# A change to a kernel

A Trainium2 kernel in Tile for eight cores. Each change is traced through the code before it is run; then its result is given, and at the end why.

## The inputs

From the reference program:

~~~python
kernel_name = 'mk_seq_preln_d1_jaxref_r8_61f6dc'
_drawn_inputs = setup_float32
def setup_float32(seed: int=0):
    np.random.seed(seed)
    _w = jnp.asarray
    def _L0_attn_setup():
        import jax, jax.numpy as jnp
        import numpy as np
        N_HEADS = 16
        HEAD_DIM = 64
        ROPE_THETA = 10000.0
        EPS = 1e-06
        def _rmsnorm(x, w):
            rms = jnp.sqrt(jnp.mean(jnp.square(x), axis=-1, keepdims=True) + EPS)
            return x / rms * w
        def _rope(x, cos, sin):
            x1, x2 = jnp.split(x, 2, axis=-1)
            return jnp.concatenate([x1 * cos - x2 * sin, x1 * sin + x2 * cos], axis=-1)
        key = jax.random.key(0)
        ks = jax.random.split(key, 3)
        B, T, C = (2, 256, 128)
        x = jax.random.normal(ks[0], (B, T, C), dtype=jnp.float32)
        wqkv = jax.random.normal(ks[1], (3 * N_HEADS * HEAD_DIM, C), dtype=jnp.float32) * C ** (-0.5)
        wo = jax.random.normal(ks[2], (C, N_HEADS * HEAD_DIM), dtype=jnp.float32) * (N_HEADS * HEAD_DIM) ** (-0.5)
        q_norm_w = jnp.ones((HEAD_DIM,), dtype=jnp.float32)
        k_norm_w = jnp.ones((HEAD_DIM,), dtype=jnp.float32)
        return {'x': x, 'wqkv': wqkv, 'wo': wo, 'q_norm_w': q_norm_w, 'k_norm_w': k_norm_w}
    _L0_attn_in = _L0_attn_setup()
    def _L0_ffn_setup():
        import math
        import jax, jax.numpy as jnp
        import numpy as np
        NUM_EXPERTS = 16
        TOP_K = 2
        CAPACITY_FACTOR = 1.25
        key = jax.random.key(0)
        k1, k2, k3, k4 = jax.random.split(key, 4)
        d, dff, E = (128, 512, NUM_EXPERTS)
        x = jax.random.normal(k1, (4, 256, d), dtype=jnp.float32)
        router_w = jax.random.normal(k2, (E, d), dtype=jnp.float32) * d ** (-0.5)
        router_b = jnp.zeros((E,), dtype=jnp.float32)
        w1 = jax.random.normal(k3, (E, d, dff), dtype=jnp.float32) * 0.02
        b1 = jnp.zeros((E, dff), dtype=jnp.float32)
        w2 = jax.random.normal(k4, (E, dff, d), dtype=jnp.float32) * 0.02
        b2 = jnp.zeros((E, d), dtype=jnp.float32)
        return {'x': x, 'router_w': router_w, 'router_b': router_b, 'w1': w1, 'b1': b1, 'w2': w2, 'b2': b2}
    _L0_ffn_in = _L0_ffn_setup()
    _d = {'L0_attn_x': _L0_attn_in['x'], 'L0_attn_wqkv': _L0_attn_in['wqkv'], 'L0_attn_wo': _L0_attn_in['wo'], 'L0_attn_q_norm_w': _L0_attn_in['q_norm_w'], 'L0_attn_k_norm_w': _L0_attn_in['k_norm_w'], 'L0_ffn_router_w': _L0_ffn_in['router_w'], 'L0_ffn_router_b': _L0_ffn_in['router_b'], 'L0_ffn_w1': _L0_ffn_in['w1'], 'L0_ffn_b1': _L0_ffn_in['b1'], 'L0_ffn_w2': _L0_ffn_in['w2'], 'L0_ffn_b2': _L0_ffn_in['b2']}
    _x0 = _d['L0_attn_x']
    _d['L0_attn_x'] = jax.random.normal(jax.random.fold_in(jax.random.key(0), 1), (8, 512, 128), dtype=_x0.dtype)
    del _x0
    return _d
def setup_float32(seed=0):
    import zlib
    import numpy as np
    out = dict(_drawn_inputs(seed))
    spreads = {'L0_attn_q_norm_w': (1.0, 0.2),
     'L0_attn_k_norm_w': (1.0, 0.2),
     'L0_ffn_router_b': (0.0, 0.294),
     'L0_ffn_b1': (0.0, 0.455),
     'L0_ffn_b2': (0.0, 0.1)}
    factors = {}
    for name, (base, spread) in spreads.items():
        noise = np.random.default_rng([zlib.crc32(name.encode()), seed]).standard_normal(out[name].shape)
        drawn = base * np.exp(spread * noise) if base else spread * noise
        out[name] = jnp.asarray(drawn.astype(out[name].dtype))
    for name, factor in factors.items():
        out[name] = (out[name] * factor).astype(out[name].dtype)
    return out
def setup_inputs():
    return {k: jnp.asarray(v).astype(jnp.bfloat16) for k, v in setup_float32(0).items()}
~~~

## The kernel

This version passes the check below.

~~~python
import numpy as np
import ml_dtypes
import concourse.bass as bass
import concourse.tile as tile
from concourse import mybir
BF = mybir.dt.bfloat16
F32 = mybir.dt.float32
I32 = mybir.dt.int32
ALU = mybir.AluOpType
ACTF = mybir.ActivationFunctionType
AX = mybir.AxisListType
T, C, H, D, E, F = 512, 128, 16, 64, 16, 512
NT = T // 128
CAP = 640
LIMIT = 60.0
def input_shard_spec():
    return {"L0_attn_x": (("core_a", "core_b", "hbm"), None, None)}
def _consts():
    p = np.arange(128)
    ident = np.eye(128)
    blk = (p[:, None] // 32 == p[None, :] // 32) / 64.0
    tri = (p[None, :] >= p[:, None]).astype(np.float64)
    su = (p[:, None] < p[None, :]).astype(np.float64)
    ones = np.ones((128, 128))
    ind = (p[:, None] // 32 == np.arange(4)[None, :]) / 64.0
    pad = np.zeros((128, 4))
    io = np.broadcast_to(np.repeat(np.where(p < BS, 1.0 + p, -0.5), 4)[None, :], (128, 512))
    bd = p[:, None] == np.arange(512)[None, :] // 128
    inv = 1.0 / 10000.0 ** (np.arange(0, 64, 2, dtype=np.float32) / 64)
    fr = np.arange(T, dtype=np.float32)[None, :] * inv[p % 32][:, None]
    allc = np.concatenate([ident, blk, tri, su, ones, ind, pad, np.cos(fr), np.sin(fr), io, bd], 1)
    return allc.astype(ml_dtypes.bfloat16)
ND = 2
BS = 128
NI = 2
NTH = 512 // BS - 1
NOV = 1024 // (BS + 1)
BM = ()
AORDER = (
    "fl0 flP fl1 Pj.0.1.0 fl2 tab.2:P tab.3:V Pj.0.0.1 Pc.0.1.0:A tab.1:V Pc.0.0.1:A Pj.0.1.1 tab.0:V Pj.0.0.0 "
    "Pc.0.1.1:A fl3 fl4 Pc.0.0.0:V sq.0.1:A TQ.1 tb.0:P TQc.1:V TQ.2 sq.0.0:V Pj.1.0.0 TQc.2:A Pc.1.0.0:V Pj.1.1.0 "
    "td.0 Pj.1.1.1 te.0:P Pc.1.1.0:A Pc.1.1.1:A ta.0 ssq.0.1 sq.1.1:A tb.1:V ssq.0.0 te.1:V ln.0.1 fb.0:P fa.0:V "
    "ln.0.0 Pj.1.0.1 rr.0 Pj.2.0.1 Pc.1.0.1:V Pc.2.0.1:V Pj.2.0.0 sq.1.0:A Pc.2.0.0:V Pj.2.1.1 Pc.2.1.1:A RB.0 "
    "ssq.1.0 sq.2.0:A td.1 ssq.1.1 ta.1 fa.1:P ln.1.0 RA.0 ln.1.1 Pj.2.1.0 rr.1 fb.1:V sc.0.0.0 Pc.2.1.0:V TQ.3 "
    "sc.0.1.0 ex.0.0.0 TQc.3:V tb.2:P tv.0 sq.2.1:V Pj.3.1.0 ex.0.1.0 sc.0.2.1 Pc.3.1.0:V ex.0.2.1 sc.0.2.0 td.2 "
    "ssq.2.0 tvc.0:A RB.1 te.2:P ex.0.2.0 sc.0.3.1 ssq.2.1 ex.0.3.1 RA.1 dB.1 ln.2.0 sc.0.1.1 ta.2 dA.1 ln.2.1 "
    "sc.0.0.1 ex.0.1.1 fb.2:V Pj.3.0.0 sel.0.2 Pj.3.1.1 Pc.3.0.0:A fa.2:V sc.0.3.0 sel.0.1 Pc.3.1.1:A Pj.3.0.1 rr.2 "
    "te.3:P vp.0.2 Pc.3.0.1:V sq.3.1:V vp.0.1 ex.0.3.0 ex.0.0.1 sc.1.3.1 sq.3.0:V vc.0.1:V ex.1.3.1 sel.0.3 "
    "sc.1.2.0 vc.0.2:A sc.1.3.0 td.3 ssq.3.1 sel.0.0 ex.1.3.0 ex.1.2.0 RB.2 ssq.3.0 sel.1.3 ln.3.1 fa.3:V dB.2 "
    "sc.1.0.1 tb.3:P ln.3.0 sc.1.1.1 RA.2 vp.0.0 ex.1.0.1 vp.0.3 vc.0.0:V dA.2 rr.3 vc.0.3:V sc.1.0.0 pv.0.2 ta.3 "
    "ex.1.1.1 pv.0.3 RB.3 fb.3:P ex.1.0.0 tv.1 nm.0.1 sc.1.1.0 two.0 ex.1.1.0 sc.1.2.1 twoc.0:V pv.0.0 pv.0.1 dB.3 "
    "tvc.1:V ex.1.2.1 sc.2.0.0 sel.1.1 nm.0.0 vp.1.0 ex.2.0.0 sc.2.0.1 sel.1.0 vp.1.2 vc.1.0:V sel.1.2 pv.1.0 "
    "vc.1.2:A sc.2.1.0 RA.3 pt.0.0 ex.2.0.1 two.1 ptc.0.0:V pv.1.1 dA.3 twoc.1:V vp.1.1 ex.2.1.0 nm.1.0 sel.2.0 "
    "sc.2.1.1 vp.1.3 ex.2.1.1 sc.2.2.0 vc.1.1:V pv.1.2 ex.2.2.0 sel.2.1 vc.1.3:V sc.2.3.0 pv.1.3 ex.2.3.0 sc.2.3.1 "
    "sc.2.2.1 nm.1.1 pt.0.1 ex.2.3.1 pt.1.0 ex.2.2.1 sel.2.3 sc.3.0.0 ptc.0.1:A ptc.1.0:V ul pv.2.0 sel.2.2 pv.2.1 "
    "ex.3.0.0 sc.3.1.1 nm.2.0 tsm.0 pt.1.1 ex.3.1.1 sc.3.0.1 ptc.1.1:V pv.2.2 ex.3.0.1 tsmc.0 sc.3.1.0 pv.2.3 "
    "ex.3.1.0 sel.3.0 sc.3.2.1 pt.2.0 nm.2.1 ex.3.2.1 tsm.1 sc.3.3.0 sel.3.1 ex.3.3.0 sc.3.2.0 ptc.2.0:V pv.3.0 "
    "pv.3.1 ex.3.2.0 tsmc.1 sc.3.3.1 pt.2.1 nm.3.0 ex.3.3.1 sel.3.2 wo.0 ptc.2.1:A sel.3.3 pv.3.2 pv.3.3 pt.3.0 "
    "nm.3.1 wo.1 ptc.3.0:A rs pt.3.1 ptc.3.1:V wo.2 "
)
ORDER = (
    "lgh xlP up.1.0 xlc up.0.0 gu.1.0 up.1.2 lgl gu.1.2 wm lg up.1.3 wm max gu.0.0 lsh mask gu.1.3 up.1.1 wm tot pc fa pre "
    "up.0.1 th cnt gu.1.1 fav up.0.2 pos gA fb gu.0.2 dn.1.0 slot dn.1.1 fbv gu.0.1 slP S.6 dn.1.2 slc:A dn.1.3 S.9 "
    "G.6 S.12 do.1:A up.0.3 xg.6:V G.9 S.0 gu.0.3 U.6 xg.9:V G.0 S.13 ge.6 U.9 gB.0 dn.0.0 xg.0:V dn.0.1 gB.1 "
    "dn.0.2 S.5 ge.9 dn.0.3 gB.2 S.10 G.5 G.13 gB.3 xg.5:V U.0 do.0:A gB.4 xg.13:V G.10 gB.5 D.9 S.1 ge.0 U.13 "
    "xg.10:V G.1 gB.6 S.11 gB.8 U.10 xg.1:V yb.9:A G.11 acc.0 S.8 ge.13 D.0 xg.11:V G.8 gB.7 U.11 S.2 gTP S.4 "
    "xg.8:A yb.0:A U.1 ge.11 S.3 G.2 gTc:V D.13 D.6 xg.2:V yb.13:V acc.1 gs.2 ge.10 fbw yb.6:V fc D.11 S.7 b2 gsc.2 "
    "fcv yb.11:A G.3 ge.1 U.2 xg.3:V G.7 D.10 sp.9:V fd xg.7:A sp.8:V yb.10:A ge.2 D.1 fdv U.8 gs.0 ge.8 G.4 gsc.0 "
    "U.7 S.15 gs.1 xg.4:V ge.7 sp.3:V G.15 sp.10:V D.8 xg.15:V U.3 gsc.1 S.14 yb.8:A G.12 ge.3 sp.0:V U.15 G.14 "
    "xg.12:V sp.6:V C.0 gs.3 xg.14:V ge.15 sp.7:V U.12 sp.5:V U.14 gsc.3 sp.4:V C.6 ge.12 sp.12:V C.8 U.4 sp.11:V "
    "C.9 sp.2:V C.11 ge.14 sp.13:V U.5 sp.1:V C.13 yb.1:V tr.14 ge.4 D.12 sp.14:V D.14 C.1 yb.12:V yb.14:V tr.15 "
    "ge.5 D.3 sp.15:V C.14 D.15 yb.3:V C.12 yb.15:A D.5 C.3 yb.5:A D.4 D.7 yb.4:A C.15 yb.7:A C.4 C.7 D.2 C.5 "
    "yb.2:A C.10 C.2 "
)
def _fconsts():
    p = np.arange(128)
    thr = np.where(p[:, None] < ND, 1e9, BS * np.arange(1.0, NTH + 1)[None, :])
    return np.concatenate([thr, np.broadcast_to(np.arange(NOV)[None, :], (128, NOV)), p[:, None], np.where(p < BS, 1.0 + p, -0.5)[:, None]], 1).astype(np.float32)
def kernel(tc: tile.TileContext, ins: dict, outs: list) -> None:
    nc = tc.nc
    x, wqkv, wo = ins["L0_attn_x"], ins["L0_attn_wqkv"], ins["L0_attn_wo"]
    qw, kw = ins["L0_attn_q_norm_w"], ins["L0_attn_k_norm_w"]
    rw, rb = ins["L0_ffn_router_w"], ins["L0_ffn_router_b"]
    w1, b1, w2, b2 = ins["L0_ffn_w1"], ins["L0_ffn_b1"], ins["L0_ffn_w2"], ins["L0_ffn_b2"]
    out = outs[0]
    cb_d = nc.inline_tensor(_consts(), name="kconst_bf")
    rm_d = nc.inline_tensor(np.tril(np.ones((8, 8), np.float32), -1), name="kconst_rank")
    fc_d = nc.inline_tensor(_fconsts(), name="kconst_f32")
    from contextlib import ExitStack
    ET = mybir.EngineType
    with ExitStack() as st:
        cp = st.enter_context(tc.sbuf_pool(name="const", bufs=1))
        wks = ExitStack()
        wk = wks.enter_context(tc.sbuf_pool(name="work", bufs=2))
        st.enter_context(tc.manual_schedule(engines={ET.PE, ET.Activation, ET.DVE, ET.Pool}))
        ps = ExitStack()
        ps_s = ps.enter_context(tc.psum_pool(name="ps_s", bufs=2))
        ps_o = ps.enter_context(tc.psum_pool(name="ps_o", bufs=1))
        ps_m = ps.enter_context(tc.psum_pool(name="ps_m", bufs=2))
        V, S, P, X = nc.vector, nc.scalar, nc.gpsimd, nc.tensor
        zt = cp.tile([128, 512], BF, name="zt")
        V.memset(zt[:], 0.0)
        def warm(n):
            pw = ps_m.tile([128, 512], F32, name="m")
            for _ in range(n):
                X.matmul(pw[:], zt[:, 0:128], zt[:], start=True, stop=True)
        warm(8)
        xs = cp.tile([128, NT, C], BF, name="xs")
        nc.sync.dma_start(out=xs[:], in_=x.rearrange("b (p j) c -> p (b j) c", j=NT))
        wrow = cp.tile([4, 32], BF, name="wrow")
        S.dma_start(out=wrow[0:2, :], in_=qw.rearrange("(h i) -> h i", h=2))
        S.dma_start(out=wrow[2:4, :], in_=kw.rearrange("(h i) -> h i", h=2))
        S.preload_act_table_set("natural_log_exp_and_others")
        cb = cp.tile([128, 648], BF, name="cb")
        nc.sync.dma_start(out=cb[:], in_=cb_d[:, 0:648])
        wqk = cp.tile([128, 2, 8, C], BF, name="wqk")
        def load_qk(lo, hi):
            for n in range(2):
                nc.sync.dma_start(out=wqk[:, n, lo:hi], in_=wqkv[1024 * n + 128 * lo:1024 * n + 128 * hi, :].rearrange("(m p) c -> p m c", p=128))
        load_qk(0, 2)
        cs = cp.tile([128, 1024], BF, name="cs")
        nc.sync.dma_start(out=cs[:], in_=cb_d[:, 648:648 + 1024])
        wvs = cp.tile([128, 8, C], BF, name="wvs")
        nc.sync.dma_start(out=wvs[:], in_=wqkv[2048:3072, :].rearrange("(n p) c -> p n c", p=128))
        load_qk(2, 8)
        wosb = cp.tile([128, 8, 128], BF, name="wosb")
        nc.sync.dma_start(out=wosb[:], in_=wo.rearrange("c (n e) -> c n e", e=128))
        b1sb = cp.tile([64, 128], BF, name="b1sb")
        nc.sync.dma_start(out=b1sb[:], in_=b1.rearrange("e (k f) -> (e k) f", f=128))
        fc = cp.tile([128, NTH + NOV + 2], F32, name="fc")
        nc.sync.dma_start(out=fc[:], in_=fc_d[:, :])
        io = cp.tile([128, 512], BF, name="io")
        nc.sync.dma_start(out=io[:], in_=cb_d[:, 1672:2184])
        kbd = cp.tile([4, 512], BF, name="kbd")
        nc.sync.dma_start(out=kbd[:], in_=cb_d[0:4, 2184:2696])
        b1r = cp.tile([4, E, 128], BF, name="b1r")
        nc.sync.dma_start(out=b1r[:], in_=b1.rearrange("e (k f) -> k e f", f=128))
        thr, iov, icol, ipl = fc[:, 0:NTH], fc[:, NTH:NTH + NOV], fc[:, NTH + NOV:NTH + NOV + 1], fc[:, NTH + NOV + 1:NTH + NOV + 2]
        rwsb = cp.tile([16, C], BF, name="rwsb")
        nc.sync.dma_start(out=rwsb[:], in_=rw[:, :])
        rbs = cp.tile([128, E], BF, name="rbs")
        nc.sync.dma_start(out=rbs[:], in_=rb.rearrange("(o e) -> o e", o=1).broadcast_to([128, E]))
        b2sb = cp.tile([16, 128], BF, name="b2sb")
        nc.sync.dma_start(out=b2sb[:], in_=b2[:, :])
        w1sb = cp.tile([128, E, F], BF, name="w1sb")
        w2sb = cp.tile([128, E, 4, C], BF, name="w2sb")
        def load_w(q):
            nc.sync.dma_start(out=w1sb[:, 4 * q:4 * q + 4], in_=w1.rearrange("e d f -> d e f")[:, 4 * q:4 * q + 4])
            nc.sync.dma_start(out=w2sb[:, 4 * q:4 * q + 4], in_=w2.rearrange("e (k p) d -> p e k d", p=128)[:, 4 * q:4 * q + 4])
        load_w(0)
        ident, blk, tri, su, ones = (cb[:, 128 * i:128 * i + 128] for i in range(5))
        cos, sin = cs[:, 0:512], cs[:, 512:1024]
        pid = nc.gpsimd.partition_id()
        rmask = cp.tile([128, 8], F32, name="rmask")
        nc.gpsimd.dma_start(out=rmask[:], in_=rm_d[bass.ds(pid, 1), :].broadcast_to([128, 8]))
        va = cp.tile([128, NT, H, 65], BF, name="va")
        P.memset(va[:, :, :, 64:65], 1.0)
        st6 = wk.tile([128, NT, 6], F32, name="l1st")
        mv = wk.tile([128, NT, 2], F32, name="l1mv")
        rs = wk.tile([128, NT], F32, name="l1rs")
        for t in range(NT):
            V.bn_stats(out=st6[:, t, :], in_=xs[:, t, :])
        for t in range(NT):
            V.bn_aggr(out=mv[:, t, :], in_=st6[:, t, :])
        S.activation(out=rs[:], in_=mv[:, :, 1], func=ACTF.Ln, bias=1e-5)
        S.activation(out=rs[:], in_=rs[:], func=ACTF.Exp, scale=-0.5)
        wexp = cp.tile([4, 4, 32], BF, name="wexp")
        V.tensor_copy(wexp[:], wrow[:].unsqueeze(1).broadcast_to([4, 4, 32]))
        wf = cp.tile([128, 4], F32, name="wf")
        pr = ps_m.tile([128, 4], F32, name="m")
        X.matmul(pr[:], wexp[:].rearrange("k j i -> k (j i)"), ident[0:4, 0:4], start=True, stop=True)
        xn = cp.tile([128, NT, C], BF, name="xn")
        for t in range(NT):
            (V if t < 3 else P).tensor_scalar(out=xn[:, t, :], in0=xs[:, t, :], scalar1=mv[:, t, 0:1], scalar2=rs[:, t:t + 1], op0=ALU.subtract, op1=ALU.mult)
        S.copy(wf[:], pr[:])
        tab = cp.tile([128, 4, 2, 512], BF, name="tab")
        def table(eng, i):
            tr, hf = ((cos, 0), (sin, 1), (sin, 0), (cos, 1))[i]
            for n in range(2):
                eng.tensor_scalar(out=tab[:, i, n, :], in0=tr, scalar1=wf[:, 2 * n + hf:2 * n + hf + 1], scalar2=0.125 if n == 0 else 1.0, op0=ALU.mult, op1=ALU.mult)
        wqT = cp.tile([128, 4, 2, 2, 128], BF, name="wqT")
        def by_half(cp_, g, pw):
            cp_(wqT[:, g].rearrange("c n h (j i) -> c n h j i", i=32), pw[:].rearrange("c (n j h i) -> c n h j i", n=2, j=4, h=2))
        def trans_qk(g, evac):
            pw = ps_m.tile([128, 512], BF, name="m")
            for n in range(4):
                X.transpose(pw[:, 128 * n:128 * n + 128], wqk[:, n // 2, 2 * g + n % 2, :], ident)
            by_half(evac, g, pw)
        xT = cp.tile([128, T], BF, name="xT")
        pt = ps_m.tile([128, 512], BF, name="m")
        for t in range(NT):
            X.transpose(pt[:, 128 * t:128 * t + 128], xn[:, t, :], ident)
        V.tensor_copy(xT[:].rearrange("c (p j) -> c j p", j=NT), pt[:].rearrange("c (j p) -> c j p", j=NT))
        trans_qk(0, S.copy)
        wvT = cp.tile([128, 1024], BF, name="wvT")
        woT = cp.tile([128, 8, 128], BF, name="woT")
        rwT = cp.tile([128, 16], BF, name="rwT")
        b1T = cp.tile([128, 64], F32, name="b1T")
        oT = cp.tile([128, 8, T], BF, name="oT")
        RAa = cp.tile([128, 4, 2, 512], BF, name="RAa")
        RBa = cp.tile([128, 4, 2, 512], BF, name="RBa")
        am, amx = cp.tile([4, 1], BF, name="am"), cp.tile([1, 4], F32, name="amx")
        bq, bd2, flag = cp.tile([1, 2], F32, name="bq"), cp.tile([1, 1], F32, name="bd2"), cp.tile([1, 1], I32, name="flag")
        offs = [0, 512, 896, 1152]
        Y = {}
        def wt(nm_, g, shape, dt=BF):
            if (nm_, g) not in Y:
                Y[nm_, g] = wk.tile(shape, dt, name=nm_)
            return Y[nm_, g]
        def mtile(k_, shape, dt):
            Y[k_] = ps_m.tile(shape, dt, name="m")
            return Y[k_]
        def cpy(eng, out_, in_):
            (S.copy if eng == "A" else V.tensor_copy)(out_, in_)
        def four_t(k_, srcs):
            pw = mtile(k_, [128, 512], BF)
            for n in range(4):
                X.transpose(pw[:, 128 * n:128 * n + 128], srcs[n], ident)
        def a_tab(eng, i):
            table(V if eng == "V" else P, i)
        def a_TQ(g):
            four_t(("TQ", g), [wqk[:, n // 2, 2 * g + n % 2, :] for n in range(4)])
        def a_TQc(eng, g):
            by_half(S.copy if eng == "A" else V.tensor_copy, g, Y["TQ", g])
        def a_Pj(g, hf, n):
            X.matmul(mtile(("Pj", g, hf, n), [128, 512], F32)[:], wqT[:, g, n, hf, :], xT[:], start=True, stop=True)
        def a_Pc(eng, g, hf, n):
            cpy(eng, wt("qk%d" % hf, g, [128, 2, 512])[:, n, :], Y["Pj", g, hf, n][:])
        def a_sq(eng, g, hf):
            o_, i_ = wt("sq%d" % hf, g, [128, 2, 512]), Y["qk%d" % hf, g]
            if eng == "A":
                S.activation(out=o_[:], in_=i_[:], func=ACTF.Square)
            else:
                V.tensor_mul(o_[:], i_[:], i_[:])
        def rot(eng, nm_, g, hf, i):
            (V if eng == "V" else P).tensor_mul(wt(nm_, g, [128, 2, 512])[:], Y["qk%d" % hf, g][:], tab[:, i])
        def a_ta(g):
            rot("V", "ta", g, 0, 0)
        def a_tb(eng, g):
            rot(eng, "tb", g, 1, 1)
        def a_td(g):
            rot("V", "td", g, 0, 2)
        def a_te(eng, g):
            rot(eng, "te", g, 1, 3)
        def a_fa(eng, g):
            (V if eng == "V" else P).tensor_add(Y["td", g][:], Y["td", g][:], Y["te", g][:])
        def a_fb(eng, g):
            (V if eng == "V" else P).tensor_sub(Y["ta", g][:], Y["ta", g][:], Y["tb", g][:])
        def a_ssq(g, n):
            ps_ = mtile(("ssq", g, n), [128, 512], F32)
            for hf in range(2):
                X.matmul(ps_[:], blk, Y["sq%d" % hf, g][:, n, :], start=hf == 0, stop=hf == 1)
        def a_ln(g, n):
            S.activation(out=wt("ln", g, [128, 2, 512], F32)[:, n, :], in_=Y["ssq", g, n][:], func=ACTF.Ln, bias=1e-6)
        def a_rr(g):
            S.activation(out=wt("rr", g, [128, 2, 512])[:], in_=Y["ln", g][:], func=ACTF.Exp, scale=-0.5)
        def a_RB(g):
            V.tensor_mul(RBa[:, g], Y["td", g][:], Y["rr", g][:])
        def a_RA(g):
            V.tensor_mul(RAa[:, g], Y["ta", g][:], Y["rr", g][:])
        def move(g, half, R):
            r2 = wt("R2", g, [128, 2, 2, 512])
            for hp in range(2):
                nc.sync.dma_start(out=r2[half:128:2, hp], in_=R[64 * hp:64 * hp + 64, g])
            Y["moved", g] = Y.get(("moved", g), 0) + 1
            if Y["moved", g] == 2:
                load_w(g)
        def a_dB(g):
            move(g, 0, RBa)
        def a_dA(g):
            move(g, 1, RAa)
        def a_sc(g, j, hp):
            w = T - 128 * j
            Y["sc", g, j, hp] = sp = ps_s.tile([128, 2, 512], F32, name="s")
            if g:
                for h in range(2):
                    b, r2 = 64 * h, Y["R2", g]
                    X.matmul(sp[:, h, 0:w], r2[b:b + 64, hp, 1, 128 * j:128 * j + 128], r2[b:b + 64, hp, 0, 128 * j:T], start=True, stop=True, tile_position=(b, 0))
                return
            for hf, R in enumerate((RBa, RAa)):
                for h in range(2):
                    b = 64 * hp + 32 * h
                    X.matmul(sp[:, h, 0:w], R[b:b + 32, g, 1, 128 * j:128 * j + 128], R[b:b + 32, g, 0, 128 * j:T], start=hf == 0, stop=hf == 1, tile_position=(b, 0))
        def a_ex(g, j, hp):
            w = T - 128 * j
            S.activation(out=wt("pT", g, [128, 4, 1280])[:, 2 * hp:2 * hp + 2, offs[j]:offs[j] + w], in_=Y["sc", g, j, hp][:, :, 0:w], func=ACTF.Exp)
        def a_sel(g, j):
            v_ = Y["pT", g][:, :, offs[j]:offs[j] + 128]
            P.affine_select(out=v_, in_=v_, pattern=[[0, 4], [1, 128]], compare_op=ALU.is_ge, fill=0.0, base=0, channel_multiplier=-1)
        def pview(g, ip):
            return Y["po", g, ip][:, :, 0:260].rearrange("p u (h d) -> p u h d", d=65)
        def a_pv(g, i):
            if i % 2 == 0:
                Y["po", g, i // 2] = ps_o.tile([128, 2, 512], F32, name="o")
            for h in range(4):
                for j in range(i + 1):
                    o = offs[j] + 128 * (i - j)
                    X.matmul(pview(g, i // 2)[:, i % 2, h, :], Y["pT", g][:, h, o:o + 128], va[:, j, 4 * g + h, :], start=j == 0, stop=j == i)
        def a_nm(g, ip):
            pov = pview(g, ip)
            rd = wk.tile([128, 2, 4], F32, name="rd")
            V.reciprocal(rd[:], pov[:, :, :, 64])
            V.tensor_mul(wt("ob", g, [128, 4, 4, 64])[:, 2 * ip:2 * ip + 2], pov[:, :, :, 0:64], rd[:].unsqueeze(3).broadcast_to([128, 2, 4, 64]))
        def a_pt(g, ip):
            pt = mtile(("pt", g, ip), [128, 2, 256], BF)
            for i in range(2):
                for n in range(2):
                    X.transpose(pt[:, n, 128 * i:128 * i + 128], Y["ob", g][:, 2 * ip + i, 2 * n:2 * n + 2, :].rearrange("p h d -> p (h d)"), ident)
        def a_ptc(eng, g, ip):
            cpy(eng, oT[:, 2 * g:2 * g + 2, 256 * ip:256 * ip + 256], Y["pt", g, ip][:])
        def a_tv(b):
            four_t(("tv", b), [wvs[:, 4 * b + n, :] for n in range(4)])
        def a_tvc(eng, b):
            cpy(eng, wvT[:, 512 * b:512 * b + 512], Y["tv", b][:])
        def a_vp(b, t):
            X.matmul(mtile(("vp", b, t), [128, 512], F32)[:], xT[:, 128 * t:128 * t + 128], wvT[:, 512 * b:512 * b + 512], start=True, stop=True)
        def a_vc(eng, b, t):
            cpy(eng, va[:, t, 8 * b:8 * b + 8, 0:64], Y["vp", b, t][:].rearrange("p (h d) -> p h d", d=64))
        def a_two(b):
            four_t(("two", b), [wosb[:, 4 * b + n, :] for n in range(4)])
        def a_twoc(eng, b):
            cpy(eng, woT[:, 4 * b:4 * b + 4].rearrange("c n e -> c (n e)"), Y["two", b][:])
        def a_tsm(b):
            n = (16, 64)[b]
            X.transpose(mtile(("tsm", b), [128, n], BF)[:], (rwsb, b1sb)[b][:], ident[0:n, 0:n])
        def a_tsmc(b):
            V.tensor_copy((rwT, b1T)[b][:], Y["tsm", b][:])
        def a_fl0():
            V.tensor_reduce(out=am[:], in_=wrow[:], op=ALU.max, axis=AX.X, apply_absolute_value=True)
        def a_flP():
            X.matmul(mtile("fl", [1, 4], F32)[:], am[:], ident[0:4, 0:4], start=True, stop=True)
        def a_fl1():
            V.tensor_copy(amx[:], Y["fl"][:])
        def a_fl2():
            V.reduce_max(out=bq[:], in_=amx[:].rearrange("o (n h) -> o n h", n=2), axis=AX.X)
        def a_fl3():
            V.tensor_mul(bd2[:], bq[:, 0:1], bq[:, 1:2])
        def a_fl4():
            V.tensor_scalar(out=flag[:], in0=bd2[:], scalar1=LIMIT / 8.0, scalar2=None, op0=ALU.is_gt)
        def a_ul():
            Y["unsafe"] = nc.values_load(flag[:], engines=(ET.PE, ET.Activation, ET.DVE, ET.Pool, ET.SP), min_val=0, max_val=1)
        def resid(px):
            X.matmul(px[:].rearrange("p t c -> p (t c)"), ident, xs[:].rearrange("p t c -> p (t c)"), start=False, stop=False)
        def wo_part(lo, hi, px, stop=False):
            for t in range(NT):
                for n in range(lo, hi):
                    X.matmul(px[:, t, :], oT[:, n, t:T:NT], woT[:, n, :], start=n == 0 and t == 0, stop=stop and t == NT - 1 and n == hi - 1)
        def a_wo(i):
            if i == 0:
                mtile("px", [128, NT, C], F32)
            wo_part(*((0, 4), (4, 6), (6, 8))[i], Y["px"], i == 2)
        def a_rs():
            resid(Y["px"])
        afns = {k_[2:]: v_ for k_, v_ in locals().items() if k_.startswith("a_")}
        for tok in AORDER.split():
            nm_, _, eng = tok.partition(":")
            nm_, *args = nm_.split(".")
            afns[nm_](*([eng] if eng else []), *map(int, args))
        px, unsafe = Y["px"], Y["unsafe"]
        x2 = cp.tile([128, NT, C], F32, name="x2")
        st6 = wk.tile([128, NT, 6], F32, name="l2st")
        mv = wk.tile([128, NT, 2], F32, name="l2mv")
        rs = wk.tile([128, NT], F32, name="l2rs")
        fks = ExitStack()
        fk = fks.enter_context(tc.sbuf_pool(name="fall", bufs=1))
        with tc.If(unsafe > 0, preferred_fallthrough_block=False):
            fM = fk.tile([128, 896], F32, name="fM")
            P.memset(fM[:], 0.0)
            P.affine_select(out=fM[:], in_=fM[:], pattern=[[-1, 896]], compare_op=ALU.is_ge, fill=-1e30, base=384, channel_multiplier=1)
            with tc.For_i(0, 4, 1) as gi:
                Rg = fk.tile([128, 2, 2, 512], BF, name="fR")
                V.tensor_copy(Rg[:, 0], RAa[:, bass.ds(gi, 1)].rearrange("p g n t -> p (g n) t"))
                V.tensor_copy(Rg[:, 1], RBa[:, bass.ds(gi, 1)].rearrange("p g n t -> p (g n) t"))
                vg = fk.tile([128, NT, 4, 65], BF, name="fv")
                for j in range(NT):
                    V.tensor_copy(vg[:, j], va[:, j, bass.ds(gi * 4, 4), :])
                fob = fk.tile([128, 4, 4, 64], BF, name="ob")
                with tc.For_i(0, 4, 1) as qi:
                    Rq = fk.tile([128, 2, 128], BF, name="fq")
                    V.tensor_copy(Rq[:], Rg[:, :, 0, bass.ds(qi * 128, 128)])
                    for h in range(4):
                        b = 32 * h
                        sp = ps_s.tile([128, 2, 512], F32, name="s")
                        for hf in range(2):
                            X.matmul(sp[:, 0, :], Rq[b:b + 32, hf, :], Rg[b:b + 32, hf, 1, :], start=hf == 0, stop=hf == 1, tile_position=(b, 0))
                        sb = fk.tile([128, 512], F32, name="fs")
                        V.tensor_add(sb[:], sp[:, 0, :], fM[:, bass.ds(384 - qi * 128, 512)])
                        nm = fk.tile([128, 1], F32, name="fm")
                        V.reduce_max(out=nm[:], in_=sb[:], axis=AX.X)
                        V.tensor_scalar(out=nm[:], in0=nm[:], scalar1=-1.0, scalar2=None, op0=ALU.mult)
                        pb_ = fk.tile([128, 512], BF, name="fp")
                        S.activation(out=pb_[:], in_=sb[:], func=ACTF.Exp, bias=nm[:])
                        ptp = ps_o.tile([128, 512], BF, name="o")
                        for j in range(NT):
                            X.transpose(ptp[:, 128 * j:128 * j + 128], pb_[:, 128 * j:128 * j + 128], ident)
                        pts = fk.tile([128, 512], BF, name="ft")
                        V.tensor_copy(pts[:], ptp[:])
                        po = ps_s.tile([128, 2, 512], F32, name="s")
                        for j in range(NT):
                            X.matmul(po[:, 0, 0:65], pts[:, 128 * j:128 * j + 128], vg[:, j, h, :], start=j == 0, stop=j == NT - 1)
                        rd = fk.tile([128, 1], F32, name="frd")
                        V.reciprocal(rd[:], po[:, 0, 64:65])
                        V.tensor_scalar(out=fob[:, bass.ds(qi, 1), h].rearrange("p q d -> p (q d)"), in0=po[:, 0, 0:64], scalar1=rd[:], scalar2=None, op0=ALU.mult)
                for ip in range(2):
                    pt = ps_o.tile([128, 2, 256], BF, name="o")
                    for i in range(2):
                        for n in range(2):
                            X.transpose(pt[:, n, 128 * i:128 * i + 128], fob[:, 2 * ip + i, 2 * n:2 * n + 2, :].rearrange("p h d -> p (h d)"), ident)
                    V.tensor_copy(oT[:, bass.ds(gi * 2, 2), 256 * ip:256 * ip + 256], pt[:])
            wo_part(0, 7, px)
            resid(px)
            wo_part(7, 8, px, True)
        fks.close()
        for t in range(NT):
            V.bn_stats(out=st6[:, t, :], in_=px[:, t, :])
        for t in range(NT):
            V.bn_aggr(out=mv[:, t, :], in_=st6[:, t, :])
        S.activation(out=rs[:], in_=mv[:, :, 1], func=ACTF.Ln, bias=1e-5)
        S.activation(out=rs[:], in_=rs[:], func=ACTF.Exp, scale=-0.5)
        S.preload_act_table_set("gelu_and_others")
        warm(8)
        xc = cp.tile([128, NT, C], F32, name="xc")
        xh = cp.tile([128, NT, C], BF, name="xh")
        xl = cp.tile([128, NT, C], BF, name="xl")
        mvb = mv[:, :, 0:1].broadcast_to([128, NT, C])
        V.tensor_sub(xc[:], px[:], mvb)
        P.tensor_add(x2[:], xc[:], mvb)
        rsb = rs[:].unsqueeze(2).broadcast_to([128, NT, C])
        for u in (0, 2):
            V.tensor_mul(xh[:, u:u + 2], xc[:, u:u + 2], rsb[:, u:u + 2])
        for t in range(NT):
            V.scalar_tensor_tensor(out=xl[:, t], in0=xc[:, t], scalar=rs[:, t:t + 1], in1=xh[:, t], op0=ALU.mult, op1=ALU.subtract)
        x2T = cp.tile([128, T], BF, name="x2T")
        pt = ps_m.tile([128, 512], BF, name="m")
        for t in range(NT):
            X.transpose(pt[:, 128 * t:128 * t + 128], xh[:, t, :], ident)
        warm(3)
        S.copy(x2T[:], pt[:])
        ps.close()
        wks.close()
        mp = st.enter_context(tc.sbuf_pool(name="moe", bufs=1))
        hp = st.enter_context(tc.sbuf_pool(name="hp", bufs=2))
        ps_h = st.enter_context(tc.psum_pool(name="ps_h", bufs=3))
        ps_y = st.enter_context(tc.psum_pool(name="ps_y", bufs=2))
        ps_r = st.enter_context(tc.psum_pool(name="ps_r", bufs=2))
        ps_c = st.enter_context(tc.psum_pool(name="ps_c", bufs=1))
        vc, sc = V.tensor_copy, S.copy
        NM = E - ND
        NBLK = NM + NI
        GG = [(a, min(a + 4, NBLK)) for a in range(0, NBLK, 4)]
        CH = ((0, 3), (3, 6), (6, 10), (10, NM))
        mt = lambda shape, dt, nm: mp.tile(shape, dt, name=nm)
        acc, gt = mt([128, NT, C], F32, "acc"), mt([128, NT, E], F32, "gt")
        HT, HB = mt([128, ND, 4, T], BF, "HT"), mt([128, NBLK, 4, 128], BF, "HB")
        YD = mt([128, ND, NT, C], F32, "YD")
        SP = mt([128, NBLK, 128, NT], BF, "SP")
        GT = mt([128, NBLK, T], BF, "GT")
        xg, YB = mt([128, NBLK, 128], BF, "xg"), mt([128, NBLK, C], BF, "YB")
        gs = mt([128, NBLK], F32, "gs")
        slot = mt([128, E, NT], BF, "slot")
        slo, gco, bco = mt([128, NI, NT], BF, "slo"), mt([128, NI, NT], BF, "gco"), mt([128, NI, 4], F32, "bco")
        gtb, gk = mt([128, NT, E], BF, "gtb"), mt([128, NT, E], F32, "gk")
        xlT, slT, gT = mt([128, T], BF, "xlT"), mt([16, T], BF, "slT"), mt([16, T], BF, "gT")
        lg, lsh, th = (mt([128, NT, E], F32, n_) for n_ in ("lg", "lsh", "th"))
        m8, ms = mt([128, NT, 8], F32, "m8"), mt([128, NT], F32, "ms")
        mask, pre, tot = mt([128, NT, E], BF, "mask"), mt([128, NT, E], BF, "pre"), mt([128, E], BF, "tot")
        pos, gpos, pm = (mt([128, NT, E], F32, n_) for n_ in ("pos", "gpos", "pm"))
        den, ks, kr = (mt([128, NT], F32, n_) for n_ in ("den", "ks", "kr"))
        cnt, off = mt([128, E], F32, "cnt"), mt([128, E], F32, "off")
        call, cm = mt([128, 8, E], F32, "call"), mt([128, 8, E], F32, "cm")
        BC = GT
        sld = tc.dram_tile([E, T], BF, name="sld")
        eid, base = mt([1, NOV + 1], I32, "eid"), mt([128, NOV], F32, "base")
        n3, nov = mt([16, NTH], F32, "n3"), mt([16, 1], BF, "nov")
        os_, ge_ = mt([16, 2], F32, "os_"), mt([16, NOV], F32, "ge_")
        selT, ef, fb = mt([16, NOV], BF, "selT"), mt([16, 2], BF, "ef"), mt([16, 128], BF, "fb")
        pcm = ps_c.tile([128, NT, C], F32, name="c")
        P.memset(pre[:, 0, :], 0.0)
        krb = kr[:].unsqueeze(2).broadcast_to([128, NT, E])
        iot = io[:].rearrange("p (s t) -> p s t", t=NT)
        Z, EV = {}, {}
        PT, ET_ = NT - 1, lambda w: w.rearrange("p e f -> p (e f)")
        rt = lambda shape, dt=F32: ps_r.tile(shape, dt, name="r")
        def copy(eng, out_, in_):
            (S.copy if eng == "A" else V.tensor_copy)(out_, in_)
        def f_up(e, k):
            Z["up", e, k] = ph = ps_h.tile([128, 512], F32, name="h")
            X.matmul(ph[:], w1sb[:, e, 128 * k:128 * k + 128], x2T[:], start=True, stop=True)
        def f_gu(e, k):
            S.activation(out=HT[:, e, k, :], in_=Z["up", e, k][:], func=ACTF.Gelu, bias=b1T[:, 4 * e + k:4 * e + k + 1])
        def f_dn(e, t):
            if t == 0:
                Z["y", e] = ps_y.tile([128, NT, C], F32, name="y")
            for k in range(4):
                X.matmul(Z["y", e][:, t, :], HT[:, e, k, 128 * t:128 * t + 128], w2sb[:, e, k, :], start=k == 0, stop=k == 3)
        def f_do(eng, e):
            copy(eng, YD[:, e], Z["y", e][:])
        def f_acc(e):
            P.tensor_mul(YD[:, e], YD[:, e], gt[:, :, e:e + 1].broadcast_to([128, NT, C]))
            P.tensor_add(acc[:], YD[:, e], (acc if Z.get("acc") else x2)[:])
            Z["acc"] = True
        def f_wm():
            X.matmul(pcm[:].rearrange("p t c -> p (t c)"), zt[:, 0:128], zt[:], start=True, stop=True)
        def f_lgh():
            Z["pl"] = rt([128, NT, E])
            for t in range(NT):
                X.matmul(Z["pl"][:, t, :], x2T[:, 128 * t:128 * t + 128], rwT[:], start=t == 0, stop=False)
        def f_xlP():
            Z["xl"] = rt([128, T], BF)
            for t in range(NT):
                X.transpose(Z["xl"][:, 128 * t:128 * t + 128], xl[:, t, :], ident)
        def f_xlc():
            V.tensor_copy(xlT[:], Z["xl"][:])
        def f_lgl():
            for t in range(NT):
                X.matmul(Z["pl"][:, t, :], xlT[:, 128 * t:128 * t + 128], rwT[:], start=False, stop=t == NT - 1)
        def f_lg():
            V.tensor_add(lg[:], Z["pl"][:], rbs[:].unsqueeze(1).broadcast_to([128, NT, E]))
        def f_max():
            for t in range(NT):
                V.max(out=m8[:, t, :], in_=lg[:, t, :])
        def f_mask():
            V.tensor_tensor(out=mask[:], in0=lg[:], in1=m8[:, :, 1:2].broadcast_to([128, NT, E]), op=ALU.is_ge)
            P.tensor_copy(pre[:, 1, :], mask[:, 0, :])
        def f_tot():
            with nc.allow_low_precision("counts up to 4"):
                V.reduce_sum(out=tot[:], in_=mask[:].rearrange("p t e -> p e t"), axis=AX.X)
        def f_pc():
            Z["pc"] = rt([128, 2, E])
            X.matmul(Z["pc"][:, 0, :], su, tot[:], start=True, stop=True)
            X.matmul(Z["pc"][:, 1, :], ones, tot[:], start=True, stop=True)
        def f_cnt():
            V.tensor_copy(cnt[:], Z["pc"][:, 1, :])
            with tc.collective(replica_groups=[list(range(8))], shared_outs=[call[:]], sems=1) as cc:
                (recv,) = cc.sems
                inc = cc.remote_dma_broadcast_einops(call[:], cnt[:], remote_sem=recv, repeat="R p f -> S p R f")
                cc.wait_inc(recv, inc, acquire=[call[:]])
        def f_pre():
            V.tensor_add(pre[:, 2, :], mask[:, 0, :], mask[:, 1, :])
            V.tensor_sub(pre[:, 3, :], tot[:], mask[:, 3, :])
        def f_pos():
            V.tensor_tensor(out=pos[:], in0=pre[:], in1=Z["pc"][:, 0:1, :].broadcast_to([128, NT, E]), op=ALU.add)
        def f_slot():
            V.scalar_tensor_tensor(out=slot[:].rearrange("p e t -> p t e"), in0=pos[:], scalar=1.0, in1=mask[:], op0=ALU.add, op1=ALU.mult)
        def f_slP():
            Z["sl"] = rt([16, T], BF)
            for t in range(NT):
                X.transpose(Z["sl"][:, 128 * t:128 * t + 128], slot[:, :, t], ident)
        def f_slc(eng):
            copy(eng, slT[:], Z["sl"][:])
            nc.sync.dma_start(out=sld[:, :], in_=slT[:])
            for lo, hi in CH:
                nc.sync.dma_start(out=BC[:, lo:hi], in_=sld[ND + lo:ND + hi, :].unsqueeze(0).broadcast_to([128, hi - lo, T]))
        def f_lsh():
            V.tensor_add(ms[:], m8[:, :, 0], m8[:, :, 1])
            V.scalar_tensor_tensor(out=lsh[:], in0=ms[:].unsqueeze(2).broadcast_to([128, NT, E]), scalar=-0.5, in1=lg[:], op0=ALU.mult, op1=ALU.add)
        def f_th():
            S.activation(out=th[:], in_=lsh[:], func=ACTF.Tanh)
        def f_gA():
            V.scalar_tensor_tensor(out=pm[:], in0=th[:], scalar=1.0, in1=mask[:], op0=ALU.add, op1=ALU.mult)
            V.reduce_sum(out=den[:], in_=pm[:], axis=AX.X)
        GB = [
            lambda: V.tensor_mul(cm[:], call[:], rmask[:].unsqueeze(2).broadcast_to([128, 8, E])),
            lambda: V.reduce_sum(out=off[:], in_=cm[:].rearrange("p r e -> p e r"), axis=AX.X),
            lambda: V.tensor_add(gpos[:], pos[:], off[:].unsqueeze(1).broadcast_to([128, NT, E])),
            lambda: V.scalar_tensor_tensor(out=gk[:], in0=gpos[:], scalar=float(CAP), in1=pm[:], op0=ALU.is_lt, op1=ALU.mult),
            lambda: V.reduce_sum(out=ks[:], in_=gk[:], axis=AX.X),
            lambda: V.scalar_tensor_tensor(out=ks[:], in0=den[:], scalar=1e-9, in1=ks[:], op0=ALU.mult, op1=ALU.add),
            lambda: V.reciprocal(kr[:], ks[:]),
            lambda: V.tensor_mul(gtb[:], gk[:], krb),
            lambda: P.tensor_mul(gt[:], gk[:], krb),
        ]
        def f_gB(j):
            GB[j]()
        def f_gTP():
            Z["gT"] = rt([16, T], BF)
            for t in range(NT):
                X.transpose(Z["gT"][:, 128 * t:128 * t + 128], gtb[:, t, :], ident)
        def f_gTc(eng):
            copy(eng, gT[:], Z["gT"][:])
        def f_b2():
            for t in range(NT):
                X.matmul(pcm[:, t, :], gT[:, 128 * t:128 * t + 128], b2sb[:], start=t == 0, stop=False)
        def f_fa():
            Z["fa"] = rt([16, 1])
            X.matmul(Z["fa"][:], tot[:], ones[:, 0:1], start=True, stop=True)
        def f_fav():
            V.tensor_tensor(out=n3[:], in0=Z["fa"][:].broadcast_to([16, NTH]), in1=thr[0:16], op=ALU.is_gt)
            with nc.allow_low_precision("small counts"):
                V.reduce_sum(out=nov[:], in_=n3[:], axis=AX.X)
        def f_fb():
            Z["fb"] = po = rt([16, 2])
            X.matmul(po[:, 0:1], su[0:16, 0:16], nov[:], start=True, stop=True)
            X.matmul(po[:, 1:2], su[0:16, 0:16], nov[:], start=True, stop=False)
            X.matmul(po[:, 1:2], ident[0:16, 0:16], nov[:], start=False, stop=True)
        def f_fbv():
            V.tensor_copy(os_[:], Z["fb"][:])
            V.tensor_copy(ef[:, 0:1], icol[0:16])
            V.tensor_scalar(out=ge_[:], in0=iov[0:16], scalar1=os_[:, 0:1], scalar2=None, op0=ALU.is_ge)
            V.tensor_scalar(out=ef[:, 1:2], in0=os_[:, 0:1], scalar1=-1.0, scalar2=-63.0, op0=ALU.mult, op1=ALU.add)
        def f_fbw():
            V.scalar_tensor_tensor(out=selT[:], in0=iov[0:16], scalar=os_[:, 1:2], in1=ge_[:], op0=ALU.is_lt, op1=ALU.mult)
            V.tensor_copy(fb[:], ef[:, 1:2].broadcast_to([16, 128]))
        def f_fc():
            Z["fc"] = po = rt([128, 2, NOV + 1])
            X.matmul(po[0:1, 0, 0:NOV], ef[:, 0:1], selT[:], start=True, stop=True)
            X.matmul(po[0:1, 0, NOV:NOV + 1], ones[0:16, 0:1], nov[:], start=True, stop=True)
            X.matmul(po[:, 1, 0:NOV], fb[:], selT[:], start=True, stop=True)
        def f_fcv():
            V.tensor_copy(eid[:], Z["fc"][0:1, 0, :])
            V.tensor_tensor(out=base[:], in0=Z["fc"][:, 1, 0:NOV], in1=iov, op=ALU.add)
            V.tensor_scalar(out=base[:], in0=base[:], scalar1=64.0, scalar2=float(BS), op0=ALU.add, op1=ALU.mult)
        def pick(sl, gc, bc, bs, ev):
            mk = hp.tile([128, NT], F32, name="mk")
            V.scalar_tensor_tensor(out=mk[:], in0=pos[:, :, bass.ds(ev, 1)].rearrange("p t e -> p (t e)"), scalar=1.0, in1=mask[:, :, bass.ds(ev, 1)].rearrange("p t e -> p (t e)"), op0=ALU.add, op1=ALU.mult)
            V.tensor_scalar(out=sl, in0=mk[:], scalar1=bs, scalar2=None, op0=ALU.subtract)
            V.tensor_copy(gc, gt[:, :, bass.ds(ev, 1)].rearrange("p t e -> p (t e)"))
            V.tensor_copy(bc, b1T[:, bass.ds(ev * 4, 4)])
        def f_fd():
            for b in range(NI):
                EV[b] = nc.values_load(eid[:, b:b + 1], engines=(ET.PE, ET.DVE), min_val=0, max_val=E - 1)
        def f_fdv():
            for b in range(NI):
                pick(slo[:, b], gco[:, b], bco[:, b], base[:, b:b + 1], EV[b])
        def f_S(i):
            s_ = slot[:, ND + i, :] if i < NM else slo[:, i - NM, :]
            V.tensor_tensor(out=SP[:, i], in0=iot, in1=s_.unsqueeze(1).broadcast_to([128, 128, NT]), op=ALU.is_equal)
        def f_G(i):
            Z["G", i] = pg = rt([128, 128])
            for t in range(NT):
                X.matmul(pg[:], xh[:, t, :], SP[:, i, :, t], start=t == 0, stop=t == PT)
        def f_xg(eng, i):
            copy(eng, xg[:, i], Z["G", i][:])
        def f_U(i):
            e = ND + i
            Z["U", i] = ph = ps_h.tile([128, 4, 128], F32, name="h")
            if i in BM:
                w = b1r[:, e, :] if i < NM else ET_(b1r[:, bass.ds(EV[i - NM], 1), :])
                X.matmul(ph[:].rearrange("p k s -> p (k s)"), w, kbd[:], start=True, stop=False)
            for k in range(4):
                w = w1sb[:, e, 128 * k:128 * k + 128] if i < NM else ET_(w1sb[:, bass.ds(EV[i - NM], 1), 128 * k:128 * k + 128])
                X.matmul(ph[:, k, :], w, xg[:, i, :], start=i not in BM, stop=i not in BM or k == 3)
        def f_ge(i):
            if i in BM:
                S.activation(out=HB[:, i], in_=Z["U", i][:], func=ACTF.Gelu)
                return
            for k in range(4):
                b_ = b1T[:, 4 * (ND + i) + k:4 * (ND + i) + k + 1] if i < NM else bco[:, i - NM, k:k + 1]
                S.activation(out=HB[:, i, k, :], in_=Z["U", i][:, k, :], func=ACTF.Gelu, bias=b_)
        def f_D(i):
            Z["D", i] = py = ps_y.tile([128, C], F32, name="y")
            for k in range(4):
                w = w2sb[:, ND + i, k, :] if i < NM else ET_(w2sb[:, bass.ds(EV[i - NM], 1), k, :])
                X.matmul(py[:], HB[:, i, k, :], w, start=k == 0, stop=k == 3)
        def f_yb(eng, i):
            copy(eng, YB[:, i], Z["D", i][:])
        def f_gs(j):
            lo, hi = GG[j]
            Z["gs", j] = pg = rt([128, 4])
            for i in range(lo, hi):
                for t in range(NT):
                    g_ = gtb[:, t, ND + i:ND + i + 1] if i < NM else gco[:, i - NM, t:t + 1]
                    X.matmul(pg[:, i - lo:i - lo + 1], SP[:, i, :, t], g_, start=t == 0, stop=t == PT)
        def f_gsc(j):
            lo, hi = GG[j]
            V.tensor_copy(gs[:, lo:hi], Z["gs", j][:, 0:hi - lo])
        def f_tr(i):
            Z["tr", i] = pt = rt([128, T], BF)
            for t in range(NT):
                X.transpose(pt[:, 128 * t:128 * t + 128], SP[:, i, :, t], ident)
        def f_sp(eng, i):
            if i < NM:
                V.tensor_scalar(out=GT[:, i], in0=BC[:, i], scalar1=ipl, scalar2=gs[:, i:i + 1], op0=ALU.is_equal, op1=ALU.mult)
            elif eng == "A":
                S.activation(out=GT[:, i], in_=Z["tr", i][:], func=ACTF.Copy, scale=gs[:, i:i + 1])
            else:
                V.tensor_scalar(out=GT[:, i], in0=Z["tr", i][:], scalar1=gs[:, i:i + 1], scalar2=None, op0=ALU.mult)
        def f_C(i):
            Z["C"] = Z.get("C", 0) + 1
            for t in range(NT):
                X.matmul(pcm[:, t, :], GT[:, i, 128 * t:128 * t + 128], YB[:, i], start=False, stop=Z["C"] == NBLK and t == PT)
        fns = {k_[2:]: v_ for k_, v_ in locals().items() if k_.startswith("f_")}
        for tok in ORDER.split():
            nm_, _, eng = tok.partition(":")
            nm_, *args = nm_.split(".")
            fns[nm_](*([eng] if nm_ in ("do", "slc", "gTc", "xg", "yb", "sp") else []), *map(int, args))
        nov_r = nc.values_load(eid[:, NOV:NOV + 1], engines=(ET.PE, ET.Activation, ET.DVE, ET.Pool, ET.SP), min_val=0, max_val=NOV)
        oh = [mp.tile([128, 2, C], BF, name="oh%d" % u) for u in range(2)]
        with tc.If(nov_r > NI, preferred_fallthrough_block=False):
            with tc.For_i(NI, nov_r, 1) as b:
                ev = nc.values_load(eid[:, bass.ds(b, 1)], engines=(ET.PE, ET.DVE), min_val=0, max_val=E - 1)
                sl = mp.tile([128, NT], BF, name="sl")
                gc = mp.tile([128, NT], BF, name="gc")
                bc = mp.tile([128, 4], F32, name="bc")
                bs = mp.tile([128, 1], F32, name="bs")
                V.tensor_copy(bs[:], base[:, bass.ds(b, 1)])
                pick(sl[:], gc[:], bc[:], bs[:], ev)
                So = mp.tile([128, 128, NT], BF, name="So")
                V.tensor_tensor(out=So[:], in0=iot, in1=sl[:].unsqueeze(1).broadcast_to([128, 128, NT]), op=ALU.is_equal)
                pg = ps_r.tile([128, 132], F32, name="r")
                for t in range(NT):
                    X.matmul(pg[:, 0:128], xh[:, t, :], So[:, :, t], start=t == 0, stop=t == NT - 1)
                for t in range(NT):
                    X.matmul(pg[:, 128:129], So[:, :, t], gc[:, t:t + 1], start=t == 0, stop=t == NT - 1)
                xo = mp.tile([128, 129], F32, name="xo")
                V.tensor_copy(xo[:], pg[:, 0:129])
                xob = mp.tile([128, 128], BF, name="xob")
                V.tensor_copy(xob[:], xo[:, 0:128])
                pt = ps_r.tile([128, T], BF, name="r")
                for t in range(NT):
                    X.transpose(pt[:, 128 * t:128 * t + 128], So[:, :, t], ident)
                GTo = mp.tile([128, T], BF, name="GTo")
                S.copy(GTo[:], pt[:])
                ph = ps_h.tile([128, 4, 128], F32, name="h")
                for k in range(4):
                    X.matmul(ph[:, k, :], w1sb[:, bass.ds(ev, 1), 128 * k:128 * k + 128].rearrange("p e f -> p (e f)"), xob[:], start=True, stop=True)
                Ho = mp.tile([128, 4, 128], BF, name="Ho")
                for k in range(4):
                    S.activation(out=Ho[:, k, :], in_=ph[:, k, :], func=ACTF.Gelu, bias=bc[:, k:k + 1])
                py = ps_y.tile([128, C], F32, name="y")
                for k in range(4):
                    X.matmul(py[:], Ho[:, k, :], w2sb[:, bass.ds(ev, 1), k, :].rearrange("p e c -> p (e c)"), start=k == 0, stop=k == 3)
                Yo = mp.tile([128, C], BF, name="Yo")
                V.tensor_scalar(out=Yo[:], in0=py[:], scalar1=xo[:, 128:129], scalar2=None, op0=ALU.mult)
                pa = ps_h.tile([128, NT, C], F32, name="h")
                for t in range(NT):
                    X.matmul(pa[:, t, :], GTo[:, 128 * t:128 * t + 128], Yo[:], start=True, stop=True)
                V.tensor_add(acc[:], acc[:], pa[:])
        for u in range(2):
            V.tensor_add(oh[u][:], acc[:, 2 * u:2 * u + 2], pcm[:, 2 * u:2 * u + 2])
        ev_ = [mp.tile([128, 8, 2 * C], BF, name="ev%d" % u) for u in range(2)]
        with tc.collective(replica_groups=[list(range(8))], shared_outs=[e_[:] for e_ in ev_], sems=2) as cc:
            incs = [cc.remote_dma_broadcast_einops(ev_[u][:], oh[u][:].rearrange("p t c -> p (t c)"), remote_sem=cc.sems[u], repeat="R p f -> S p R f") for u in range(2)]
            for u in range(2):
                cc.wait_inc(cc.sems[u], incs[u], acquire=[ev_[u][:]])
        ov = out.rearrange("b (p j) c -> p b (j c)", j=NT)
        for u in range(2):
            nc.sync.dma_start(out=ov[:, :, 2 * C * u:2 * C * u + 2 * C], in_=ev_[u][:])
~~~

## The check

Each version is built for the chip and then run in the instruction-level simulator with its race detector on. The run must end, and the outputs must be finite and agree with the reference within bounds. A version can fail by a data race, a semaphore race, a deadlock, NaN or inf, wrong values, a read of memory that it has not written, or a refusal by the build. The simulator fills memory that was never written with NaN and refuses most reads of bytes that still belong to an earlier tile. Tile gives a tile its slot at its first write; tiles of one tag take their slots in the order in which the code first writes them, while other ready work may be reordered; a deadlock over slots is found when the kernel is built.

## Change 1, to the kernel above

~~~diff
--- before.py
+++ after.py
@@ -675,10 +675,20 @@
                 S.activation(out=GT[:, i], in_=Z["tr", i][:], func=ACTF.Copy, scale=gs[:, i:i + 1])
             else:
                 V.tensor_scalar(out=GT[:, i], in0=Z["tr", i][:], scalar1=gs[:, i:i + 1], scalar2=None, op0=ALU.mult)
+        CL = []
         def f_C(i):
-            Z["C"] = Z.get("C", 0) + 1
-            for t in range(NT):
-                X.matmul(pcm[:, t, :], GT[:, i, 128 * t:128 * t + 128], YB[:, i], start=False, stop=Z["C"] == NBLK and t == PT)
+            CL.append(i)
+            if len(CL) <= NBLK - 3:
+                for t in range(NT):
+                    X.matmul(pcm[:, t, :], GT[:, i, 128 * t:128 * t + 128], YB[:, i], start=False, stop=len(CL) == NBLK - 3 and t == PT)
+                if len(CL) == NBLK - 3:
+                    V.tensor_add(acc[:], acc[:], pcm[:])
+            elif len(CL) == NBLK:
+                for u in range(2):
+                    Z["q", u] = (ps_c.tile([128, 2, C], F32, name="c") if u else ps_h.tile([128, 2, C], F32, name="h"))
+                    for n_, c_ in enumerate(CL[-3:]):
+                        for t in range(2):
+                            X.matmul(Z["q", u][:, t, :], GT[:, c_, 128 * (2 * u + t):128 * (2 * u + t) + 128], YB[:, c_], start=n_ == 0 and t == 0, stop=n_ == 2 and t == 1)
         fns = {k_[2:]: v_ for k_, v_ in locals().items() if k_.startswith("f_")}
         for tok in ORDER.split():
             nm_, _, eng = tok.partition(":")
@@ -727,7 +737,7 @@
                     X.matmul(pa[:, t, :], GTo[:, 128 * t:128 * t + 128], Yo[:], start=True, stop=True)
                 V.tensor_add(acc[:], acc[:], pa[:])
         for u in range(2):
-            V.tensor_add(oh[u][:], acc[:, 2 * u:2 * u + 2], pcm[:, 2 * u:2 * u + 2])
+            V.tensor_add(oh[u][:], acc[:, 2 * u:2 * u + 2], Z["q", u][:])
         ev_ = [mp.tile([128, 8, 2 * C], BF, name="ev%d" % u) for u in range(2)]
         with tc.collective(replica_groups=[list(range(8))], shared_outs=[e_[:] for e_ in ev_], sems=2) as cc:
             incs = [cc.remote_dma_broadcast_einops(ev_[u][:], oh[u][:].rearrange("p t c -> p (t c)"), remote_sem=cc.sems[u], repeat="R p f -> S p R f") for u in range(2)]
~~~

### Trace

1. The hunks in order.
- Hunk 1 adds a list `CL` and rewrites `f_C`. The first 13 calls still accumulate into `pcm` (pool `ps_c`, tag "c", bufs=1). Call 13 also issues `V.tensor_add(acc[:], acc[:], pcm[:])`. Calls 14 and 15 only append. Call 16 creates `Z["q", 0]` from `ps_h` (tag "h", bufs=3) and `Z["q", 1]` from `ps_c` (tag "c"), each [128,2,128] fp32, and runs 2 x 3 x 2 matmuls.
- Hunk 2 changes the PSUM operand of the final add from `pcm[:, 2u:2u+2]` to `Z["q", u][:]`.

2. Counts. `NM` = 16 - 2 = 14 and `NBLK` = 14 + 2 = 16, so `NBLK - 3` = 13. The C tokens in `ORDER` are 0, 6, 8, 9, 11, 13, 1, 14, 12, 3, 15, 4, 7, 5, 10, 2, which makes 16. Call 13 is C.7, and `CL[-3:]` at call 16 is [5, 10, 2]. Each block from 0 to 15 is therefore used exactly once, 13 in `pcm` and 3 in the q tiles. No call is left out.

3. The `pcm` group. Does shortening the chain leave its flags wrong? `f_b2` opens with `start=t == 0` and `stop=False`. C.0 (call 1) runs with `start=False` and `stop` false, since 1 is not 13. C.1 (call 7) does the same. C.7 (call 13) has `stop` true only at t = 3. b2 stands before C.0 in `ORDER`, and `f_wm` comes earlier still. The group holds b2 plus 13 blocks and closes before the Vector read. On the flag side it is sound.

4. The new Vector instruction. Its operands are `acc` (SBUF, fp32, [128,4,128]) and `pcm` (PSUM, fp32, [128,4,128]), with the output in place on `acc`. The Trainium skill's page "PSUM — Partial Sum Buffer" allows a VectorE instruction at most one tensor input from PSUM; this one has exactly one. The in-place output has the same access pattern as input 0, so no element is read after being overwritten by another.

5. Who wrote `acc` before this read? `acc.0` and `acc.1` run on Pool: `P.tensor_add(acc[:], YD[:, e], (acc if Z.get("acc") else x2)[:])`. Both tokens precede even C.0. The first gives x2 + YD0 and the second adds YD1. Could Vector read before Pool finishes? They are different engines on one tile, and Tile records the read-after-write and emits the wait. The write of `acc` after Pool's own accesses is ordered by the same dependency. `acc` then holds the residual, the dense experts, b2 and 13 blocks.

6. Neighbours on Vector. The add sits after `yb.3:V`, the last earlier Vector token. The remaining tokens D.2, C.5, `yb.2:A`, C.10 and C.2 put no work on Vector. Its next instructions are the load of `nov_r` and then those of the overflow block or the final adds. No earlier Vector work is held up by a later PE one.

7. The second tile of tag "c". Bufs=1, so `Z["q", 1]` takes the bank of `pcm`. Can it be written while `pcm` is still needed? The accessors of `pcm` are `f_wm`, `f_b2`, the 13 C calls and the new add. The old final read `pcm[:, 2 * u:2 * u + 2]` is removed, and nothing in the overflow loop names `pcm`. So the release of `pcm` hangs on the new add. PE's first q1 matmul waits for Vector's add, which waits for C.7, earlier on PE. Vector waits for nothing later than that. There is no cycle, no PE write meets Vector in that bank, and no stale handle survives.

8. The "h" slot for `Z["q", 0]`. Are the three slots free when C.2 comes? Earlier users are up.* tiles, released by `gu`, and U.* tiles, released by `ge`. The last U tokens are U.14, U.4 and U.5; ge.14, ge.4 and ge.5 all stand before C.2 in `ORDER`. ScalarE reaches them without any input from the q matmuls. The slot comes free.

9. The overflow loop with one "h" slot held. `Z["q", 0]` lives until the final add after the `If`. Inside, `ph` and `pa` both use "h": is there a deadlock? Three slots less one leaves two. `ph` is read by the four Gelu activations before `pa` is written, so one would suffice, and two are available. Even under rotation, q0, `ph` and `pa` take three different slots. Tag "c" is not used in the loop. A PSUM tile held across the `If` and read afterwards keeps its own bank, so the loop cannot overwrite it.

10. PSUM space. The new tiles are 2 x 128 x 4 = 1024 bytes, padded to one bank, under existing tags whose maximum is already one bank. Banks: 3 + 2 + 2 + 1 = 8, unchanged. `CL` is a Python list and takes no memory.

11. Accumulation in q. For u = 0 the order is: c 5, t 0, start true; c 5, t 1, start false; c 10, t 0 and 1, false; c 2, t 0, then t 1 with stop. Does the t = 1 write at c 5 add onto an old U tile's data? That PSUM page states that a first matmul clears the written bits of the whole 2 KiB bank in the quadrants it writes. The output spans all 128 partitions, so the bits of columns 128 to 255 are clear and c 5, t 1 overwrites. c 10 and c 2 then accumulate. For u = 1 the same holds in the other bank, which has no other open group: `pcm` was closed and evacuated.

12. Indices. u = 0 reads `GT` columns 0 to 127 and 128 to 255; u = 1 reads 256 to 383 and 384 to 511. These match `acc[:, 0:2]` and `acc[:, 2:4]`. The operands are bf16 in SBUF with K = 128, a legal form.

13. Sources for 5, 10 and 2. `sp.5:V`, `sp.10:V` and `sp.2:V` write `GT`; `yb.5:A`, `yb.10:V` and `yb.2:A` write `YB`. The latest is `yb.2:A`, directly after C.5 and before C.10. All precede the matmuls of C.2, and the reads carry Tile's dependencies. Deferring C.5 and C.10 only makes them later.

14. Final add. `oh[u]` is [128,2,128], as are the `acc` slice and `Z["q", u][:]`. There is one PSUM input. If the overflow runs, `acc` grows by `pa` on Vector after the new add, in order through Tile's tracking; if not, `acc` is complete already. The sum is the former one reassociated in fp32, before the same bf16 rounding.

15. Names. `locals()` is filtered on `f_`, so `CL` is not picked up. `f_C` only reads it by closure and mutates it, and C tokens carry no engine argument.

16. Weighing. No fault was found. The riskiest new access is the reuse of the `pcm` bank by `Z["q", 1]`, closed by `V.tensor_add(acc[:], acc[:], pcm[:])` as the last accessor of `pcm`. Next is the slot held across the overflow loop, closed by the two remaining "h" slots. The forecast is a pass.

Verdict before the run: it passes the check (chance of passing: 93 in 100).

### Result

The version passed the check.

## Why change 1 passed

A near version deadlocked:

~~~text
concourse.bass_interp.DeadlockException: Deadlock detected!
Tile h_2035 (needed by I-1979, BassTileConditionalBlock from kernel.py::699) is waiting for a slot of tag 'h' (without tag= or offset=, a tile's tag is its name) of pool 'ps_h' (bufs=3); only 2 of that tag's slots are held (by h_1949, h_1956), but this control-flow block can't start until as many are free as its body uses.
If the tiles on a line above must be live at the same time, raise bufs= for their tag or give some of them another tag.
Core 0, ins I-2058, InstTensorTensor from kernel.py::740 deadlocked waiting for instruction I-2057, InstTensorTensor from kernel.py::738 to complete in instruction I-2058
[cut]
~~~

From that version to this one:

~~~diff
--- before.py
+++ after.py
@@ -686,5 +686,5 @@
             elif len(CL) == NBLK:
                 for u in range(2):
-                    Z["q", u] = ps_h.tile([128, 2, C], F32, name="h")
+                    Z["q", u] = (ps_c.tile([128, 2, C], F32, name="c") if u else ps_h.tile([128, 2, C], F32, name="h"))
                     for n_, c_ in enumerate(CL[-3:]):
                         for t in range(2):
~~~

The weak place is the `tc.If(nov_r > NI, ...)` block that stands between the q matmuls and the final adds. Both q tiles are read only after it, by `V.tensor_add(oh[u][:], acc[:, 2 * u:2 * u + 2], Z["q", u][:])`, so their slots stay held across it. The body writes `ph` and `pa`, both of tag "h".

The near version took both q tiles from `ps_h`, and its message says that two of three slots were held, by h_1949 and h_1956 (likely the two q tiles), while the block "can't start until as many are free as its body uses". One slot was free; the body has two "h" tiles. The holders are released only by adds behind the block, hence the cycle. The rule comes from the message.

Here `ps_c.tile([128, 2, C], F32, name="c") if u else ps_h.tile(...)` leaves one q tile in "h" and two slots free, which is what the body needs; it uses no tag "c". The single "c" slot is free for q1 because `V.tensor_add(acc[:], acc[:], pcm[:])` is now the last reader of `pcm`, and it waits on nothing later than the 13th C call. In the kernel before the change, the only PSUM tile held across the block was `pcm`, in "c".

The trace in hindsight. The forecast was right. Step 9 decided it: one "h" slot held, two left, two tiles in the body. Its count matches the message's rule, but one remark is false. It says "`ph` is read by the four Gelu activations before `pa` is written, so one would suffice". By the message the block cannot start until as many slots are free as its body uses; the near version had one of three free and deadlocked, so two are needed. Step 13 also misquotes a token: `ORDER` has `yb.10:A`, not `yb.10:V`, so ScalarE writes that block of `YB`; the token still stands before C.10, and the conclusion is unaffected. The other counts hold: 16 C tokens, 13 in `pcm`, 3 in q, 8 banks. The pass settles the doubts of steps 7 and 8 about slots for the build. It settles nothing about the chip: not run there.

To carry over. When a change makes a PSUM tile live across a Tile `If` block, count the slots of its tag held at entry against all the tiles of that tag in the body, without assuming that the body can reuse one slot in turn.
